# A change to a kernel

A Trainium2 kernel in Tile. Each change is traced through the code before it is run; then its result is given, and at the end why.

## The inputs

From the reference program:

~~~python
kernel_name = 'mk_seq_preln_d2_jaxref_r4_2d83eb'
~~~

The reference program's inputs, by name, type and shape:

~~~text
L0_attn_x: float32 [2, 1024, 512]
L0_attn_Wq: float32 [16, 512, 32]
L0_attn_bq: float32 [16, 32]
L0_attn_Wk: float32 [16, 512, 32]
L0_attn_bk: float32 [16, 32]
L0_attn_Wv: float32 [16, 512, 32]
L0_attn_bv: float32 [16, 32]
L0_attn_Wo: float32 [512, 512]
L0_attn_bo: float32 [512]
L0_ffn_gate_w: float32 [32, 512]
L0_ffn_w_gate_proj: float32 [32, 192, 512]
L0_ffn_w_up_proj: float32 [32, 192, 512]
L0_ffn_w_down_proj: float32 [32, 512, 192]
L1_attn_w_in: float32 [2048, 512]
L1_attn_w_param: float32 [2064, 512]
L1_attn_w_out: float32 [512, 1024]
L1_ffn_lut: float32 [16]
L1_ffn_gate_idx: int32 [1376, 512]
L1_ffn_up_idx: int32 [1376, 512]
L1_ffn_down_idx: int32 [512, 1376]
~~~

## The kernel

This version passes the check below. Parts that the changes do not touch are left out, as marked.

~~~python
from contextlib import ExitStack
from itertools import chain, islice
import concourse.bass as bass
import concourse.tile as tile
from concourse import mybir
from concourse._compat import with_exitstack
F32 = mybir.dt.float32
I32 = mybir.dt.int32
U32 = mybir.dt.uint32
BF16 = mybir.dt.bfloat16
AF = mybir.ActivationFunctionType
ALU = mybir.AluOpType
AX = mybir.AxisListType
PSUM = bass.MemoryType.PSUM
DRAM = bass.MemoryType.DRAM
P = 128
B, T, D = 2, 1024, 512
NT = B * T
NBLK = NT // P
NCC = D // P
# ... lines 21 to 25 left out
E, I, TOPK = 32, 192, 8
NPAIR = E // 2
NHC = 2 * I // P
TT = 512
# ... lines 30 to 34 left out
ROW = D + 1 + E
SH, SD, CT = 16, 64, 8
NHP = SH // 2
NCH = 8
ST = 128
NST = T // ST
NSEQ = ST // 64
SCH = ST // CT
FI, NLUT = 1376, 16
NFC = (FI + P - 1) // P
FTAIL = FI - (NFC - 1) * P
def _moments(nc, g, x_sb, blk, mv):
    stats = g["small"].tile([P, 6], F32, tag="ln_st", name="ln_st")
    nc.vector.bn_stats(stats, x_sb[:, blk, :])
    nc.vector.bn_aggr(mv, stats)
def _norms(nc, g, x_sb, blocks):
    n = len(blocks)
    mv = g["small"].tile([P, n, 2], F32, tag="ln_mv", name="ln_mv")
    for i, blk in enumerate(blocks):
        _moments(nc, g, x_sb, blk, mv[:, i, :])
    rstd = g["small"].tile([P, n], F32, tag="ln_rs", name="ln_rs")
    nc.scalar.activation(rstd, mv[:, :, 1], AF.Sqrt, bias=g["eps"])
    return mv, rstd
def _normed(nc, x_sb, i, blk, norms, pool, row):
    mv, rstd = norms
    xn = pool.tile([P, row[1]], F32, tag=row[0], name="ln_xn")[:, :D]
    nc.vector.tensor_scalar(
        xn, x_sb[:, blk, :], mv[:, i, 0:1], rstd[:, i : i + 1], ALU.subtract, ALU.mult
    )
    return xn
def _turn(nc, g, xn, blk, xnT, psum, tag):
    pt = psum.tile([P, NCC, P], F32, tag=tag, name="ln_pt")
    for cc in range(NCC):
        nc.tensor.transpose(pt[:, cc, :], xn[:, cc * P : (cc + 1) * P], g["ident"])
    nc.scalar.copy(xnT[:, :, blk * P : (blk + 1) * P], pt)
def _layer_norm(nc, g, x_sb, blocks, xnT, pool, psum, tag):
    norms = _norms(nc, g, x_sb, blocks)
    nc.vector.reciprocal(norms[1], norms[1])
    for i, blk in enumerate(blocks):
        xn = _normed(nc, x_sb, i, blk, norms, pool, ("ln_xn", D))
        _turn(nc, g, xn, blk, xnT, psum, tag)
class _Router:
    def __init__(self, tc, g, x_sb, a, pool, rows, acc, kept, left, ready):
        nc = tc.nc
        self.tc, self.g, self.x_sb, self.kept = tc, g, x_sb, kept
        self.pool, self.rows, self.acc, self.left, self.ready = pool, rows, acc, left, ready
        self.sent = [[[] for _ in range(TOPK)] for _ in range(B)]
# ... lines 82 to 87 left out
        self.before = pool.tile([P, P], F32, tag="before", name="before")
# ... lines 89 to 99 left out
        self.first = pool.tile([P, E], I32, tag="first", name="first")
        nc.gpsimd.iota(self.first, pattern=[[CAP, E]], base=1, channel_multiplier=0)
        self.last = pool.tile([P, E], I32, tag="last", name="last")
        nc.gpsimd.iota(self.last, pattern=[[CAP, E]], base=CAP, channel_multiplier=0)
        self.room = pool.tile([P, E], F32, tag="room", name="room")
    def count(self, more):
        s = self.pool.tile([P, E], F32, tag="earlier", name="earlier", bufs=3)
        if self.earlier is None:
            self.tc.nc.vector.tensor_copy(s, more)
        else:
            self.tc.nc.vector.tensor_tensor(s, self.earlier, more, ALU.add)
# ... lines 111 to 115 left out
    def second(self, bank):
        nc = self.tc.nc
        nc.vector.tensor_scalar(
            self.room, self.total(bank), -1.0, float(CAP), ALU.mult, ALU.add
        )
        nc.vector.tensor_scalar(self.room, self.room, float(BACK), None, ALU.min)
        self.earlier = None
    def route(self, blocks, wk, row_of, bank, apart=False):
# ... lines 124 to 128 left out
        mv = g["small"].tile([P, n, 2], F32, tag="ln_mv", name="ln_mv")
        for i, blk in enumerate(blocks):
            _moments(nc, g, x_sb, blk, mv[:, i, :])
            if apart and i + 1 < n:
                yield
        for to in (self.acc[0], self.kept):
# ... lines 135 to 138 left out
        rstd = g["small"].tile([P, n], F32, tag="ln_rs", name="ln_rs")
        nc.scalar.activation(rstd, mv[:, :, 1], AF.Sqrt, bias=g["eps"])
        yield
        nc.vector.reciprocal(rstd, rstd)
        xr = []
        logits = wk.tile([P, n, E], F32, tag="logits", name="logits")
        for i, blk in enumerate(blocks):
            row = row_of(blk)
            xr.append(row)
            nc.vector.tensor_scalar(
                row[:, :D], x_sb[:, blk, :], mv[:, i, 0:1], rstd[:, i : i + 1],
# ... lines 150 to 153 left out
        xT = []
        for row in xr:
# ... lines 156 to 158 left out
            xT.append(wk.tile([P, NCC, P], F32, tag="rt_xT", name="rt_xT", bufs=n))
            nc.scalar.copy(xT[-1], pt)
            yield
        pl = bank("l", [P, n, E])
        for i in range(n):
            for cc in range(NCC):
                nc.tensor.matmul(
                    pl[:, i, :], lhsT=xT[i][:, cc, :],
# ... lines 167 to 181 left out
        for i in range(n):
            more = self.earlier is not None
            nc.tensor.matmul(
                pp[:, i, :], lhsT=self.before, rhs=chosen[:, i, :], start=True, stop=not more
            )
            if more:
# ... lines 188 to 195 left out
        if behind:
            nc.vector.tensor_tensor(valid, pp, each(self.room), ALU.is_lt)
            nc.vector.tensor_tensor(valid, valid, chosen, ALU.mult)
            nc.vector.tensor_tensor(key, each(self.last), pp, ALU.subtract)
        else:
            nc.vector.scalar_tensor_tensor(valid, pp, float(CAP), chosen, ALU.is_lt, ALU.mult)
            nc.vector.tensor_tensor(key, pp, each(self.first), ALU.add)
# ... lines 203 to 221 left out
        nc.vector.reciprocal(den, den)
# ... lines 223 to 235 left out
    def send(self, routed, places, after=None):
        tc = self.tc
        blocks, xr, idx = routed
        for k in places:
            for i, blk in enumerate(blocks):
# ... lines 241 to 256 left out
    def finish(self, bank):
        nc = self.tc.nc
        more = self.pool.tile([P, E], F32, tag="more", name="more")
        nc.vector.tensor_tensor(more, self.total(bank), self.room, ALU.subtract)
        most = self.pool.tile([P, 1], F32, tag="most", name="most")
        nc.vector.tensor_reduce(most, more, AX.X, ALU.max)
# ... lines 263 to 267 left out
def _attention(tc, g, x_sb, a, router, gates, load_gates, make_experts):
    nc = tc.nc
    rows, acc, ready = router.rows, router.acc, router.ready
    with ExitStack() as ctx:
        wp = ctx.enter_context(tc.tile_pool(name="at_w", bufs=1, side="right"))
        ps_f = ctx.enter_context(tc.tile_pool(name="at_ps_f", bufs=2, space=PSUM))
# ... lines 274 to 276 left out
        wk = inner.enter_context(tc.tile_pool(name="at_wk", bufs=2))
        pp = inner.enter_context(tc.tile_pool(name="at_p", bufs=1))
        rp = inner.enter_context(tc.tile_pool(name="at_row", bufs=4))
        ps_s = inner.enter_context(tc.tile_pool(name="at_ps_s", bufs=4, space=PSUM))
# ... lines 281 to 290 left out
        def load_qk(n):
# ... lines 292 to 295 left out
            for t, c in zip(w[n], (0, 2 * I)):
# ... lines 297 to 309 left out
        for i in range(2):
            nc.scalar.dma_start(out=bvo[:, i, :], in_=a["bvo"][i].partition_broadcast(P))
# ... lines 312 to 316 left out
        def clear():
            for n in range(E * CAPB):
                yield rows[1 + n * P : 1 + (n + 1) * P, :], blank
            for n in range(NBLK + 1):
                yield acc[1][n * P : (n + 1) * P, :], blank[:, :D]
            yield acc[0][NT : NT + P, :], blank[:, :D]
        clearing = clear()
        def clear_some(n, after):
            for dst, src in islice(clearing, n):
                t = nc.sync.dma_start(out=dst, in_=src)
# ... lines 327 to 342 left out
        def normalise(b):
            for grp in range(TBLK // 4):
                blocks = range(b * TBLK + grp * 4, b * TBLK + grp * 4 + 4)
                norms = _norms(nc, g, x_sb, blocks)
                yield
                nc.vector.reciprocal(norms[1], norms[1])
                before = None
                for i, blk in enumerate(blocks):
                    xn = _normed(nc, x_sb, i, blk, norms, rp, ("row", ROW))
                    if before:
                        _turn(nc, g, *before, xnT, ps_f, "f")
                    before = xn, blk % TBLK
# ... lines 355 to 383 left out
        def project_qk(i):
            b, gi = divmod(i, NG)
# ... lines 386 to 388 left out
            for hf in range(2):
                tok = slice(hf * 512, (hf + 1) * 512)
                for s, (dst, wn) in enumerate(((q, "wq"), (k, "wk"))):
# ... lines 392 to 400 left out
                    for j in range(4):
                        r, to = j * DH, (j % 2) * 2 * DH
                        o = dst[to : to + DH, j // 2, tok]
# ... lines 404 to 417 left out
        room = 4
# ... lines 419 to 421 left out
        ):
            k0 = 0
            while k0 <= tb:
                if not room:
                    units.append([])
                    room = 4
                k1 = min(tb + 1, k0 + room)
                units[-1].append((tb, pr, k0, k1))
                room -= k1 - k0
                k0 = k1
        def maxima(i, psum, tag):
            q, k = qa[i % 2], ka[i % 2]
            mx = mxs[i] = g["small"].tile(
# ... lines 435 to 438 left out
            for unit in units:
                sp = [psum.tile([P, 512], F32, tag=tag, name="sp") for _ in range(2)]
                at = []
                c0 = 0
                for tb, pr, k0, k1 in unit:
# ... lines 444 to 455 left out
                for hh in range(2):
                    for (tb, pr, k0, k1), (c0, c1) in zip(unit, at):
# ... lines 458 to 492 left out
        division = iter(())
        def finish(i, qt, y):
# ... lines 495 to 503 left out
            sm = g["small"].tile([P, 16], F32, tag="sm", name="sm", bufs=2)
            nc.sync.dma_start(out=sm, in_=sums.rearrange("j (c f) -> (j c) f", f=16))
            yield
            nc.vector.reciprocal(sm, sm)
            nc.sync.dma_start(out=inv.rearrange("j (c f) -> (j c) f", f=16), in_=sm)
            rb = wk.tile([P, 2, 512], F32, tag="rb", name="rb", bufs=1)
            for j in range(4):
                r = (0, 96)[j % 2]
                nc.sync.dma_start(
                    out=rb[r : r + DH, j // 2, :], in_=inv[j].partition_broadcast(DH)
# ... lines 514 to 521 left out
        def scores(i, qt, kb):
# ... lines 523 to 525 left out
            for j in range(4):
                half = slice((j % 2) * 64, (j % 2) * 64 + 64)
                st = ps_s.tile([P, 512], F32, tag="s", name="st")
                nc.tensor.matmul(
                    st[:, c0:],
# ... lines 531 to 541 left out
                e = nc.scalar.activation(pT[:, c0:], st[:, c0:], AF.Exp)
# ... lines 543 to 579 left out
        def run(steps):
            for _ in steps:
                pass
        def route_first():
# ... lines 584 to 588 left out
            def routing():
                for blk in range(0, TBLK, 2):
                    while blk > 2 * len(sent) + 2:
                        yield
                    routed = yield from router.route([blk, blk + 1], wk, row_of, bank)
                    ready.append(router.send(routed, range(TOPK)))
                    yield
            def sending():
                for _ in range(TBLK // 2):
                    while not ready:
                        yield
                    yield from ready.pop(0)
                    sent.append(True)
            return routing(), sending()
        def route_last(y):
            experts = make_experts()
            psum = ctx.enter_context(tc.tile_pool(name="rt_ps", bufs=1, space=PSUM))
            router.mask = None
            experts.banks = {"g": (psum, "g", 3), "t": (psum, "t", 2), "o": (ps_f, "f", 2)}
            def bank(tag, shape):
                if tag == "t":
                    return psum.tile(shape, F32, tag="t", name="rt_t", bufs=2)
                return psum.tile(shape, F32, tag="p", name="rt_" + tag)
# ... lines 612 to 619 left out
            for i, blocks in enumerate(parts):
# ... lines 621 to 623 left out
            def go(r, n=1):
                for _ in range(n):
                    done = advance(routes[r])
                    if done:
                        routed[r] = done[0]
                        run(router.send(routed[r], range(places[r])))
            work = experts.ahead()
            next(work)
            router.second(bank)
# ... lines 633 to 654 left out
        def first_groups():
# ... lines 656 to 659 left out
            for u, _ in enumerate(maxima(0, ps_s, "s")):
# ... lines 661 to 665 left out
        def group(i, beside, sending):
            b, gi = divmod(i, NG)
# ... lines 668 to 670 left out
            more = maxima(i + 1, ps_f, "f") if follows else iter(())
            y = None
            blocks = [(qt, kb) for qt in range(2) for kb in range(4 * qt + 4)]
            made = []
            def one(n):
                nonlocal y
                qt, kb = blocks[n]
                if kb == 0:
                    y = [ps_y.tile([P, 512], F32, tag="y", name="y") for _ in range(2)]
                values(i, qt, kb, made[n], y)
            for n in range(0, len(blocks), 2):
                if n:
                    next(more, None)
                ps, e = scores(i, *blocks[n])
                made.append(ps)
                next(more, None)
                made.append(scores(i, *blocks[n + 1])[0])
                clear_some(8, e)
                if n not in (0, 2):
                    next(more, None)
                elif n == 0:
                    next(more, None)
# ... lines 693 to 698 left out
                if n in (4, 6):
                    next(more, None)
# ... lines 701 to 704 left out
                for _ in range(3):
                    next(sending, None)
            ahead = project_qk(i + 2) if i + 2 < ngr else iter(())
            if i + 2 == NG:
                run(beside)
            run(more)
            first, second = (fold(i + 1, hf) if follows else iter(()) for hf in range(2))
            next(first, None)
            next(ahead, None)
            run(first)
            next(second, None)
            one(len(blocks) - 1)
            for _ in range(2):
                next(ahead, None)
            run(second)
            run(ahead)
            next(division, None)
        ngr = B * NG
        ordered = {getattr(mybir.EngineType, n) for n in ("PE", "DVE", "Activation")}
        with tc.manual_schedule(engines=ordered):
            first_groups()
            beside, sending = iter(()), iter(())
            for i in range(ngr):
# ... lines 728 to 737 left out
                if i == NG - 1:
                    out = project_out(0, yT[0])
                    for _ in range(4):
# ... lines 741 to 745 left out
            for _ in sending:
# ... lines 747 to 751 left out
        with tc.manual_schedule(engines=ordered):
            return route_last(y)
def _look_up(tc, g, a, pool, lut, ffn_w):
# ... lines 755 to 757 left out
    for src, dst in (("gidx", "wg"), ("uidx", "wu")):
        for cc in range(NCC):
            for hf in range(2):
                cols = slice(hf * half, (hf + 1) * half)
                pieces.append((P, half, a[src][:, cc, cols], ffn_w[dst][:, cc, cols]))
    for fc in range(NFC - 1):
        pieces.append((P, D, a["didx"][:, fc, :], ffn_w["wd"][:, fc, :]))
    pieces.append((FTAIL, D, a["didx_tail"], ffn_w["wd_tail"]))
    def load(n, width, src, dst):
        idx = pool.tile([P, half], I32, tag="idx", name="idx", bufs=2)[:n, :width]
        nc.sync.dma_start(out=idx, in_=src)
        return idx
    def shorten(idx, n, width, src, dst):
# ... lines 771 to 773 left out
    idx = load(*pieces[0])
    yield
    short = shorten(idx, *pieces[0])
    for i, (n, width, src, dst) in enumerate(pieces):
        more = pieces[i + 1 : i + 2]
        acc = pool.tile([P, half], F32, tag="acc", name="acc", bufs=2)[:n, :width]
        for k in range(NLUT):
            if k == 0:
                nc.vector.tensor_scalar(
                    acc, short, float(k), lut[:n, k : k + 1], ALU.is_equal, ALU.mult
                )
            else:
                hit = pool.tile([P, half], BF16, tag="hit", name="hit", bufs=2)[:n, :width]
                nc.vector.tensor_scalar(hit, short, float(k), None, ALU.is_equal)
                nc.vector.scalar_tensor_tensor(
                    acc, hit, lut[:n, k : k + 1], acc, ALU.mult, ALU.add
                )
            if k == 1 and more:
                idx = load(*more[0])
            if k == NLUT - 2 and more:
                ahead = shorten(idx, *more[0])
            if k == NLUT - 1:
                nc.sync.dma_start(out=dst, in_=acc)
            yield
        if more:
            short = ahead
def _expert_gates(tc, a, loaded):
    nc = tc.nc
    HB = P // 2
    def load(e, pool, bufs):
        wgu = pool.tile([P, NCC, 2 * I], F32, tag="wgu", name="wgu", bufs=bufs)
        m, t = ((0, P), (HB, 0))[e % 2]
        for s, n in enumerate(("wg", "wu")):
            src = a[n][e // 2]
            c = e % 2 * I
            nc.sync.dma_start(
                out=wgu[:, :, s * P : (s + 1) * P], in_=src[:, :, c + m : c + m + P]
            )
            nc.sync.dma_start(
                out=wgu[:, :, 2 * P + s * HB : 2 * P + (s + 1) * HB],
                in_=src[:, :, c + t : c + t + HB],
            )
        loaded[e] = wgu
    return load
class _Experts:
    def __init__(self, tc, g, a, router, pools, gates, load_gates, loaded):
        self.tc, self.g, self.a, self.router = tc, g, a, router
        self.wk, self.dw = pools
# ... lines 822 to 828 left out
        self.xg, self.wds, self.turned, self.made = {}, {}, {}, {}
# ... lines 830 to 832 left out
        pool, tag, bufs = self.banks[kind]
# ... lines 834 to 838 left out
    def load_rows(self, p):
# ... lines 840 to 854 left out
        tc.declare_no_dep(
            got.ins, group="sent", keep=[s.ins for s in needed],
            reason="the others bring no row of this part",
# ... lines 858 to 860 left out
    def load_weights(self, n):
# ... lines 862 to 866 left out
        HB = P // 2
# ... lines 868 to 893 left out
    def gates(self, p, m):
        nc = self.tc.nc
        HB = P // 2
# ... lines 897 to 905 left out
        if m == 0:
# ... lines 907 to 909 left out
            self.made[p] = hT, hU, s
            self.first = nc.scalar.activation(s[:, :cols], pg, AF.Silu)
        elif m == 1:
            hT, hU, s = self.made[p]
            nc.vector.tensor_tensor(hT[:, :cols], s[:, :cols], pg, ALU.mult)
        else:
            hU = self.made[p][1]
            s = self.wk.tile([P, most], F32, tag="s", name="s", bufs=3)
            nc.scalar.activation(s[HB:, :cols], pg[:HB], AF.Silu)
# ... lines 919 to 922 left out
    def down(self, p):
# ... lines 924 to 926 left out
        HB, HD = P // 2, D // 2
        n = self.blocks(p)
        hT, hU, _ = self.made[p]
        wd, (_, tok, rw) = self.wds[self.order[p][0]], self.turned[p]
# ... lines 931 to 934 left out
        sums = [(j, o) for j, o, _, _ in pieces]
# ... lines 936 to 940 left out
        for j, o, cols, _ in pieces:
# ... lines 942 to 950 left out
        for j, o in sums:
# ... lines 952 to 955 left out
            nc.gpsimd.indirect_dma_start(
                out=self.router.acc[to][:, :],
# ... lines 958 to 961 left out
    def part(self, p):
# ... lines 963 to 978 left out
    def ahead(self):
# ... lines 980 to 1002 left out
    def rest(self, sends, fetch):
        tc, a = self.tc, self.a
        nc = tc.nc
        with ExitStack() as ctx:
            def pool(name, bufs, space=None):
                kw = {} if space is None else {"space": space}
                return ctx.enter_context(
                    tc.tile_pool(name=name, bufs=bufs, reuse_waits="tile", **kw)
# ... lines 1011 to 1019 left out
            def send(k):
                for routed, places in sends:
                    if places == [k]:
                        for _ in self.router.send(routed, places, self.first):
                            pass
# ... lines 1025 to 1030 left out
            for p in range(2, len(self.order)):
                n, back = self.order[p]
                for i, _ in enumerate(self.part(p)):
                    if i == 0 and not back and n + 1 < TOPK:
                        send(n + 1)
                    if p > 4:
                        for _ in range(1 + back + (i < 1 + (not back))):
                            next(look_up, None)
                if back and n >= TOPK:
                    got = next(fetch, None)
                    if got:
                        _after(tc, got, self.first)
            self.down(len(self.order) - 1)
            for _ in chain(look_up, fetch):
                pass
def _left_over(tc, g, kept, a, left, acc):
    nc = tc.nc
    with ExitStack() as ctx:
        wp = ctx.enter_context(tc.tile_pool(name="ex_w", bufs=1))
        wk = ctx.enter_context(tc.tile_pool(name="ex_wk", bufs=1))
# ... lines 1051 to 1068 left out
        for tt in range(NTT):
            blocks = range(TT // P)
            tok = slice(tt * TT, (tt + 1) * TT)
# ... lines 1072 to 1074 left out
            nc.sync.dma_start(out=sums, in_=acc[tok, :].rearrange("(n p) d -> p n d", p=P))
            xnT = wk.tile([P, NCC, TT], F32, tag="xnT", name="xnT")
            norms = _norms(nc, g, x, blocks)
            nc.vector.reciprocal(norms[1], norms[1])
            for i, blk in enumerate(blocks):
                xn = _normed(nc, x, i, blk, norms, wk, ("ln_xn", D))
                _turn(nc, g, xn, i, xnT, ps_o, "o")
            for pair in range(NPAIR):
                w = {}
                for n, m in (("wg", 2 * I), ("wu", 2 * I), ("wd", D)):
# ... lines 1085 to 1088 left out
                nc.scalar.dma_start(out=rw[:, 0, :], in_=e0.partition_broadcast(P))
                nc.scalar.dma_start(out=rw[: P // 2, 1, :], in_=e0.partition_broadcast(P // 2))
                nc.scalar.dma_start(out=rw[P // 2 :, 1, :], in_=e1.partition_broadcast(P // 2))
                nc.scalar.dma_start(out=rw[:, 2, :], in_=e1.partition_broadcast(P))
                hT = wk.tile([P, NHC, TT], F32, tag="hT", name="hT")
                for c in range(NHC):
                    pg = ps_g.tile([P, TT], F32, tag="g", name="pg")
                    pu = ps_u.tile([P, TT], F32, tag="u", name="pu")
                    for dst, n in ((pg, "wg"), (pu, "wu")):
                        for cc in range(NCC):
                            nc.tensor.matmul(
                                dst,
# ... lines 1101 to 1106 left out
                    nc.scalar.activation(s, pg, AF.Silu)
                    nc.gpsimd.tensor_tensor(s, s, rw[:, c, :], ALU.mult)
                    nc.vector.tensor_tensor(hT[:, c, :], s, pu, ALU.mult)
                for j, blk in enumerate(blocks):
# ... lines 1111 to 1117 left out
            nc.sync.dma_start(out=acc[tok, :].rearrange("(n p) d -> p n d", p=P), in_=sums)
def _state_space(tc, g, a, w, acc, x3, then, big, last):
    nc = tc.nc
    HB = P // 2
    NROW = B * SCH
    with ExitStack() as ctx:
        def pool(name, bufs, space=None):
            kw = {} if space is None else {"space": space}
            return ctx.enter_context(
                tc.tile_pool(name=name, bufs=bufs, reuse_waits="tile", **kw)
            )
        one = pool("ss_one", 1)
        xp = pool("ss_x", 2)
        wk = pool("ss_wk", 2)
        ps_f = pool("ss_ps_f", 2, PSUM)
        ps_t = pool("ss_ps_t", 2, PSUM)
        ps_c = pool("ss_ps_c", 1, PSUM)
        dr = pool("ss_dr", 3, DRAM)
        tri, wdt = w["tri"], w["wdt"]
        mask = one.tile([P, P], F32, tag="mask", name="mask")
# ... lines 1138 to 1144 stand in the diff
            for b in range(B):
# ... lines 1146 to 1157 stand in the diff
            yield
            t = xT[st] = xp.tile([P, NCC, B, ST], F32, tag="xT", name="xT")
            for b in range(B):
                xn = wk.tile([P, D], F32, tag="xn", name="xn")
                nc.vector.tensor_scalar(
                    xn, x[:, b, :], mv[:, b, 0:1], rstd[:, b : b + 1],
                    ALU.subtract, ALU.mult,
                )
                pt = ps_t.tile([P, NCC, P], F32, tag="t", name="xn_ps")
                for cc in range(NCC):
                    nc.tensor.transpose(pt[:, cc, :], xn[:, cc * P : (cc + 1) * P], g["ident"])
                nc.scalar.copy(t[:, :, b, :], pt)
            yield
            pd = ps_t.tile([P, B, SH], F32, tag="t", name="dt_ps")
# ... lines 1172 to 1174 left out
                        pd[:, b, :], lhsT=t[:, cc, b, :], rhs=wdt[:, cc, :],
                        start=cc == 0, stop=cc == NCC - 1,
                    )
            dt = wk.tile([P, B, SH], F32, tag="dt", name="dt", bufs=1)
            nc.vector.tensor_copy(dt, pd)
            dt_rows = dr.tile([B, ST, SH], F32, tag="dt_rows", name="dt_rows")
            nc.sync.dma_start(out=dt_rows.rearrange("b p h -> p b h"), in_=dt)
            d = wk.tile([NROW, P], F32, tag="d", name="d", bufs=1)
# ... lines 1183 to 1188 stand in the diff
            nc.scalar.activation(d, d, AF.Exp)
            nc.scalar.activation(d, d, AF.Ln, bias=1.0)
            nc.vector.tensor_scalar(neg, neg, 0.0, None, ALU.min)
            la = wk.tile([NROW, P], F32, tag="la", name="la", bufs=1)
            def order(ap):
                return ap.rearrange("n (t h) -> n h t", t=CT)
            nc.vector.tensor_tensor(
                la.rearrange("n (h t) -> n h t", t=CT), order(neg), order(d), ALU.subtract
            )
            yield
            pt = ps_t.tile([P, NROW], F32, tag="t", name="la_ps")
# ... lines 1200 to 1202 left out
            pc = ps_t.tile([P, P + NROW], F32, tag="t", name="cs_ps")
            nc.tensor.matmul(pc[:NROW, :P], lhsT=laT, rhs=tri, start=True, stop=True)
            nc.tensor.matmul(pc[:, P:], lhsT=tri, rhs=laT, start=True, stop=True)
            c = csT[st] = wk.tile([P, NROW], F32, tag="csT", name="csT", bufs=3)
            nc.vector.tensor_copy(c, pc[:, P:])
            nc.vector.tensor_copy(la, pc[:NROW, :P])
            rows = cs_rows[st] = dr.tile([B, NSEQ, NCH, P], F32, tag="cs_rows", name="cs_rows")
            nc.sync.dma_start(out=rows.rearrange("b s c p -> (b s c) p"), in_=la)
            yield
        def features(st):
            f = ft[st] = {}
            def group(wn, c0):
                pf = ps_f.tile([P, B, ST], F32, tag="f", name="pf")
                for cc in range(NCC):
                    nc.tensor.matmul(
                        pf, lhsT=w[wn][:, cc, c0 : c0 + P], rhs=xT[st][:, cc],
                        start=cc == 0, stop=cc == NCC - 1,
                    )
                return pf
            for n, wn in (("b", "wb"), ("c", "wc"), ("x", "win")):
                f[n] = big.tile([P, SCH, SH, CT], F32, tag="ft_" + n, name="ft_" + n)
                for hp in range(NHP):
                    pf = group(wn, hp * P)
                    for b in range(B):
                        for h2 in range(2):
                            dst = f[n][b * HB : (b + 1) * HB, :, 2 * hp + h2, :]
# ... lines 1229 to 1235 stand in the diff
                    yield
                f[n] = f[n].rearrange("p c h t -> p c (h t)")
            gate[st] = big.tile([P, B, NHP, ST], F32, tag="gate", name="gate")
            for hp in range(NHP):
                pf = group("win", SH * SD + hp * P)
                if hp % 2:
                    nc.vector.tensor_copy(gate[st][:, :, hp, :], pf)
                else:
                    nc.scalar.copy(gate[st][:, :, hp, :], pf)
# ... lines 1245 to 1258 stand in the diff
                nc.tensor.transpose(pt[:, 1, s, :], f["x"][:, s * NCH + c, :], g["ident"])
            bx = wk.tile([P, 2, NSEQ, B, SD], F32, tag="bx", name="bx")
            nc.scalar.copy(bx.rearrange("p k s b d -> p k s (b d)"), pt)
            dec = wk.tile([P, NSEQ, B, P], F32, tag="dec", name="dec")
            for s, b, r in rows_of(c):
                nc.vector.scalar_tensor_tensor(
                    dec[:, s, b], csb[:, s, b], csT[st][:, r : r + 1], mask,
# ... lines 1266 to 1271 stand in the diff
                for s in range(NSEQ):
                    nc.gpsimd.tensor_tensor(
                        xd[:, s], bx[:, 1, s],
                        dec[:, s, :, P - 1 : P].to_broadcast([P, B, SD]), ALU.mult,
                    )
            if c > 0:
                ec = wk.tile([P, NSEQ, P], F32, tag="ec", name="ec")
                for b in range(B):
                    half = slice(b * HB, (b + 1) * HB)
# ... lines 1281 to 1287 stand in the diff
            ps_cb = [
                ps_c.tile([P, NSEQ, P], F32, tag=f"cb{b}", name=f"cb{b}") for b in range(B)
            ]
            for s in range(NSEQ):
                for b in range(B):
                    half = slice(b * HB, (b + 1) * HB)
                    ch = s * NCH + c
                    nc.tensor.matmul(
                        ps_cb[b][:, s, :], lhsT=f["b"][half, ch, :], rhs=f["c"][half, ch, :],
                        start=True, stop=True,
                    )
            wgt = wk.tile([P, NSEQ, B, P], F32, tag="wgt", name="wgt")
            for b in range(B):
                nc.vector.tensor_tensor(wgt[:, :, b, :], ps_cb[b], dec[:, :, b, :], ALU.mult)
            return wgt
        state = [None]
        def products(k, bx, xd, cd, ec, wgt):
            st, c = divmod(k, NCH)
            last = c == NCH - 1
            if not last:
                ps_st = ps_c.tile([P, NSEQ, SD], F32, tag="st", name="ps_st")
                for s in range(NSEQ):
                    for b in range(B):
                        nc.tensor.matmul(
                            ps_st[b * HB : (b + 1) * HB, s, :],
                            lhsT=bx[:, 0, s, b, :], rhs=xd[:, s, b, :],
                            start=True, stop=True,
                        )
            ps_y = ps_c.tile([P, NSEQ, P], F32, tag="y", name="ps_y")
            first = {}
            for s in range(NSEQ):
                for b in range(B):
                    m = nc.tensor.matmul(
                        ps_y[b * HB : (b + 1) * HB, s, :],
                        lhsT=bx[:, 1, s, b, :], rhs=wgt[:, s, b, :],
                        start=s == 0, stop=c == 0 and s == NSEQ - 1,
                    )
                    if s:
                        _after(tc, m, first[b], mybir.DependencyClass.NoSync)
                    first.setdefault(b, m)
            if c > 0:
                for s in range(NSEQ):
                    for b in range(B):
                        half = slice(b * HB, (b + 1) * HB)
                        m = nc.tensor.matmul(
                            ps_y[half, s, :], lhsT=state[0][half, s, :], rhs=cd[half, s, :],
                            start=False, stop=s == NSEQ - 1,
                        )
            if not last:
                new = wk.tile([P, NSEQ, SD], F32, tag="state", name="state")
                if c == 0:
                    nc.vector.tensor_copy(new, ps_st)
                else:
                    for s in range(NSEQ):
                        nc.vector.scalar_tensor_tensor(
                            new[:, s, :], state[0][:, s, :], ec[:, s, P - 1 : P],
# ... lines 1344 to 1346 left out
            for b in range(B):
# ... lines 1348 to 1350 left out
                for h2 in range(2):
                    gt = gate[st][h2 * HB : (h2 + 1) * HB, b].rearrange(
                        "p h (s c t) -> p s c h t", c=NCH, t=CT
                    )[:, :, c]
                    nc.vector.tensor_tensor(gt, y[:, :, :, h2, :], gt, ALU.mult)
        def project_out(st):
            for b in range(B):
                po = ps_t.tile([P, D], F32, tag="t", name="so")
                for hp in range(NHP):
                    nc.tensor.matmul(
                        po, lhsT=gate[st][:, b, hp, :], rhs=w["wout"][:, hp, :],
                        start=hp == 0, stop=hp == NHP - 1,
                    )
                x = xs[st][:, b, :]
                nc.vector.tensor_tensor(x, x, po, ALU.add)
                r = block(st, b) * P
                nc.sync.dma_start(out=x3[r : r + P, :], in_=x)
                yield
# ... lines 1369 to 1411 stand in the diff
    def __init__(self, tc, g, x3, out, big):
        self.tc, self.g, self.x3, self.out, self.big = tc, g, x3, out, big
        self.hT, self.xT = {}, {}
    def rows(self, fc):
        return FTAIL if fc == NFC - 1 else P
    def tokens(self, tt):
        return [b * TBLK + 2 * tt + i for i in range(2) for b in range(B)]
    def load(self, x, blocks):
        for j, blk in enumerate(blocks):
            self.tc.nc.sync.dma_start(
                out=x[:, j, :], in_=self.x3[blk * P : (blk + 1) * P, :]
            )
    def room(self, tt):
        self.xT[tt] = self.big.tile([P, NCC, TT], F32, tag="gate", name="f_xT")
        self.hT[tt] = [
            self.big.tile([P, 4, TT], F32, tag=f"ft_{n}", name="f_hT") for n in "bcx"
        ]
    def unit(self, tt, fc, pool, tag):
        nc = self.tc.nc
# ... lines 1431 to 1437 stand in the diff
                    start=cc == 0, stop=cc == NCC - 1,
                )
        s = pool.tile([P, TT], F32, tag=tag, name="s")
        nc.scalar.activation(s[:n, :], p[0][:n, :], AF.Silu)
# ... lines 1442 to 1465 stand in the diff
        with ExitStack() as ctx:
            def pool(name, bufs, space=None):
                kw = {} if space is None else {"space": space}
                return ctx.enter_context(
                    tc.tile_pool(name=name, bufs=bufs, reuse_waits="tile", **kw)
                )
            wk = pool("ff_wk", 2)
            self.banks = [(pool("ff_ps_g", 2, PSUM), "g"), (pool("ff_ps_u", 2, PSUM), "u")]
            ps_o = pool("ff_ps_o", 2, PSUM)
            ps_t = pool("ff_ps_t", 2, PSUM)
            wd = self.weights[2]
            def rows_of(tt):
                x = wk.tile([P, TT // P, D], F32, tag="x", name="x")
                self.load(x, self.tokens(tt))
                return x
            def normalise(tt):
                x = rows_of(tt)
                self.room(tt)
                _layer_norm(nc, g, x, range(TT // P), self.xT[tt], wk, ps_t, "t")
                return x
            def down(tt, x):
                for j, blk in enumerate(self.tokens(tt)):
                    po = ps_o.tile([P, D], F32, tag="o", name="po")
                    for fc in range(NFC):
                        n = self.rows(fc)
                        nc.tensor.matmul(
                            po, lhsT=self.hT[tt][fc // 4][:n, fc % 4, j * P : (j + 1) * P],
                            rhs=wd[:n, fc, :], start=fc == 0, stop=fc == NFC - 1,
                        )
                    nc.vector.tensor_tensor(x[:, j, :], x[:, j, :], po, ALU.add)
                    nc.sync.dma_start(
                        out=self.out[blk * P : (blk + 1) * P, :], in_=x[:, j, :]
                    )
            x = rows_of(0)
# ... lines 1500 to 1506 stand in the diff
                if tt + 1 < NTT:
                    x = normalise(tt + 1)
            down(*pending)
@with_exitstack
def kernel_body(ctx: ExitStack, tc: tile.TileContext, a: dict, out: bass.AP):
    nc = tc.nc
    const = ctx.enter_context(tc.tile_pool(name="const", bufs=1))
    small = ctx.enter_context(tc.tile_pool(name="small", bufs=4))
    dram = ctx.enter_context(tc.tile_pool(name="dram", bufs=1, space=DRAM))
# ... lines 1516 to 1520 left out
    nc.scalar.dma_start(out=lut, in_=a["lut"][0].partition_broadcast(P))
    g = {
        "small": small, "eps": eps, "ident": ident, "lut": lut,
    }
    rows = dram.tile([1 + E * CAP + NT * TOPK, ROW], F32, tag="rows", name="rows")
    acc = [dram.tile([NT + P, D], F32, tag=f"acc{i}", name=f"acc{i}") for i in range(2)]
    kept = dram.tile([NT, D], F32, tag="kept", name="kept")
    x3 = dram.tile([NT, D], F32, tag="x3", name="x3")
    ffn_w = {
        "wg": dram.tile([P, NCC, FI], F32, tag="f_wg", name="f_wg"),
        "wu": dram.tile([P, NCC, FI], F32, tag="f_wu", name="f_wu"),
# ... lines 1532 to 1535 left out
    first = ExitStack()
    pool = first.enter_context(tc.tile_pool(name="route", bufs=1))
    with tc.tile_pool(name="tokens", bufs=1, side="right") as tok:
        x_sb = tok.tile([P, NBLK, D], F32, tag="x", name="x_sb")
        router = _Router(tc, g, x_sb, a, pool, rows, acc, kept, left, [])
        gates = first.enter_context(tc.tile_pool(name="se_w", bufs=1))
        loaded = {}
        load_gates = _expert_gates(tc, a, loaded)
        def make_experts():
            pools = [
                first.enter_context(tc.tile_pool(name=n, bufs=1, reuse_waits="tile"))
# ... lines 1547 to 1551 left out
    second = ExitStack()
    wo = second.enter_context(
        tc.tile_pool(name="ss_wo", bufs=1, side="right", reuse_waits="tile")
    )
    third = ExitStack()
    wf = third.enter_context(
        tc.tile_pool(name="ss_wf", bufs=1, side="right", reuse_waits="tile")
# ... lines 1559 to 1570 left out
        yield nc.sync.dma_start(out=w["wout"], in_=a["wout"])
        yield nc.sync.dma_start(out=w["tri"], in_=a["consts"][:, 1, :])
        yield nc.sync.dma_start(out=w["wdt"], in_=a["wdt"])
    with tc.manual_schedule(
        engines={getattr(mybir.EngineType, n) for n in ("PE", "DVE", "Activation")}
# ... lines 1576 to 1578 left out
    first.close()
    with tc.If(some > 0):
        _left_over(tc, g, kept, a, left, acc[0])
    def last_weights():
        third.close()
        lw = second.enter_context(
            tc.tile_pool(name="ff_w", bufs=1, side="right", reuse_waits="tile")
        )
        wg = lw.tile([P, NCC, FI], F32, tag="wg", name="wg")
        wu = lw.tile([P, NCC, FI], F32, tag="wu", name="wu")
        for c in range(0, FI, 688):
            for t, n in ((wg, "wg"), (wu, "wu")):
                nc.sync.dma_start(out=t[:, :, c : c + 688], in_=ffn_w[n][:, :, c : c + 688])
        wd = lw.tile([P, NFC, D], F32, tag="wd", name="wd")
        nc.sync.dma_start(out=wd[:, : NFC - 1, :], in_=ffn_w["wd"])
        nc.sync.dma_start(out=wd[:FTAIL, NFC - 1, :], in_=ffn_w["wd_tail"])
# ... lines 1595 to 1601 stand in the diff
    import numpy as np
    head, tok = np.divmod(np.arange(P), CT)
    time = tok * SH + head
    tri = (time[:, None] <= time[None, :]).astype(np.float32)
    strict = (time[:, None] > time[None, :]).astype(np.float32)
    causal = np.triu(np.full((P, P), F32_MIN, np.float32), k=1)
    return np.ascontiguousarray(
        np.stack([np.eye(P, dtype=np.float32), tri, strict, causal], axis=1)
    )
def layout(inputs):
# ... lines 1612 to 1622 left out
    out = {
# ... lines 1624 to 1634 left out
        "wg": experts(i["L0_ffn_w_gate_proj"]),
        "wu": experts(i["L0_ffn_w_up_proj"]),
# ... lines 1637 to 1650 left out
def kernel(**inputs):
# ... lines 1652 to 1654 left out
    from concourse import mybir as _mybir
    from concourse.bass_utils import run_bass_kernel_spmd as _run
# ... lines 1657 to 1668 left out
~~~

## The check

Each version is built for the chip and then run in the instruction-level simulator with its race detector on. The run must end, and the outputs must be finite and agree with the reference within bounds. A version can fail by a data race, a semaphore race, a deadlock, NaN or inf, wrong values, a read of memory that it has not written, or a refusal by the build. The simulator fills memory that was never written with NaN and refuses most reads of bytes that still belong to an earlier tile. Tile gives a tile its slot at its first write; tiles of one tag take their slots in the order in which the code first writes them, while other ready work may be reordered; a deadlock over slots is found when the kernel is built.

## Change 1, to the kernel above

~~~diff
--- before.py
+++ after.py
@@ -1138,7 +1138,8 @@
         nc.vector.tensor_scalar(mask, tri, 1.0, 1e30, ALU.subtract, ALU.mult)
         def block(st, b):
             return (b * T + st * ST) // P
-        xs, xT, cs_rows, csT, gate, ft = {}, {}, {}, {}, {}, {}
+        xs, xT, cs_rows, csT, gate, ft, csbs = {}, {}, {}, {}, {}, {}, {}
+        busy = [False]
         def prepare(st):
             x = xs[st] = xp.tile([P, B, D], F32, tag="x", name="x", bufs=3)
             part = wk.tile([P, B, D], F32, tag="part", name="part", bufs=1)
@@ -1146,12 +1147,13 @@
                 r = slice(block(st, b) * P, (block(st, b) + 1) * P)
                 nc.sync.dma_start(out=x[:, b, :], in_=acc[0][r, :])
                 nc.sync.dma_start(out=part[:, b, :], in_=acc[1][r, :])
+            yield
             mv = g["small"].tile([P, B, 2], F32, tag="ln_mv", name="ln_mv")
             for b in range(B):
                 nc.vector.tensor_tensor(x[:, b, :], x[:, b, :], part[:, b, :], ALU.add)
-                stats = g["small"].tile([P, 6], F32, tag="ln_st", name="ln_st")
-                nc.vector.bn_stats(stats, x[:, b, :])
-                nc.vector.bn_aggr(mv[:, b, :], stats)
+                _moments(nc, g, x, b, mv[:, b, :])
+                if b == 0:
+                    yield
             rstd = g["small"].tile([P, B], F32, tag="ln_rs", name="ln_rs")
             nc.scalar.activation(rstd, mv[:, :, 1], AF.Sqrt, bias=g["eps"])
             nc.vector.reciprocal(rstd, rstd)
@@ -1183,6 +1185,7 @@
             nc.sync.dma_start(
                 out=d, in_=dt_rows.rearrange("b (n t) h -> (b n) (t h)", t=CT)
             )
+            yield
             neg = wk.tile([NROW, P], F32, tag="neg", name="neg", bufs=1)
             nc.vector.tensor_scalar(neg, d, -1.0, None, ALU.mult)
             nc.vector.tensor_tensor(d, d, neg, ALU.min)
@@ -1229,7 +1232,7 @@
                             src = pf[h2 * HB : (h2 + 1) * HB, b, :].rearrange(
                                 "p (c t) -> p c t", t=CT
                             )
-                            if h2 == 0:
+                            if h2 == 0 and not busy[0]:
                                 nc.scalar.copy(dst, src)
                             else:
                                 nc.vector.tensor_copy(dst, src)
@@ -1245,14 +1248,18 @@
                 yield
         def rows_of(c):
             return [(s, b, b * SCH + s * NCH + c) for s in range(NSEQ) for b in range(B)]
+        def load(k):
+            if k < NST * NCH:
+                st, c = divmod(k, NCH)
+                csb = csbs[k] = wk.tile([P, NSEQ, B, P], F32, tag="csb", name="csb", bufs=3)
+                for s in range(NSEQ):
+                    nc.sync.dma_start(
+                        out=csb[:, s], in_=cs_rows[st][:, s, c, :].partition_broadcast(P)
+                    )
         def begin(k):
             st, c = divmod(k, NCH)
             f = ft[st]
-            csb = wk.tile([P, NSEQ, B, P], F32, tag="csb", name="csb", bufs=3)
-            for s in range(NSEQ):
-                nc.sync.dma_start(
-                    out=csb[:, s], in_=cs_rows[st][:, s, c, :].partition_broadcast(P)
-                )
+            csb = csbs.pop(k)
             pt = ps_t.tile([P, 2, NSEQ, P], F32, tag="t", name="bx_ps")
             for s in range(NSEQ):
                 nc.tensor.transpose(pt[:, 0, s, :], f["b"][:, s * NCH + c, :], g["ident"])
@@ -1266,6 +1273,7 @@
                     ALU.subtract, ALU.min,
                 )
             nc.scalar.activation(dec, dec, AF.Exp)
+            yield
             xd = cd = ec = None
             if c < NCH - 1:
                 xd = wk.tile([P, NSEQ, B, SD], F32, tag="xd", name="xd")
@@ -1281,7 +1289,8 @@
                     nc.scalar.activation(ec[half], csb[half, :, b, :], AF.Exp)
                 cd = wk.tile([P, NSEQ, P], F32, tag="cd", name="cd")
                 nc.gpsimd.tensor_tensor(cd, f["c"][:, c :: NCH, :], ec, ALU.mult)
-            return bx, dec, xd, cd, ec
+            made[k] = bx, dec, xd, cd, ec
+        made = {}
         def weights(k, dec):
             st, c = divmod(k, NCH)
             f = ft[st]
@@ -1369,43 +1378,59 @@
         def step(it, n=1):
             for _ in range(n):
                 next(it, None)
-        for st in range(2):
-            for _ in prepare(st):
-                pass
-        for _ in features(0):
+        first, second, feats = prepare(0), prepare(1), features(0)
+        for of, n in ((first, 1), (second, 1), (first, 3), (feats, 4), (first, 1), (feats, 3),
+                      (second, 1), (feats, 2), (second, 1), (feats, 1), (first, 1), (feats, 4),
+                      (first, 1), (second, 1), (feats, 4), (second, 1), (feats, 5), (second, 1),
+                      (feats, 4), (second, 1), (feats, 6)):
+            step(of, n)
+        load(0)
+        load(1)
+        for _ in begin(0):
             pass
-        begun = begin(0)
-        wgt = weights(0, begun[1])
+        wgt = weights(0, made[0][1])
+        ahead = iter(())
         for st in range(NST):
             lasts = iter(())
             if st == NST - 1:
                 last.weights = then()
                 last.banks = [(ps_f, "f"), (ps_f, "f")]
-                lasts = last.begin(wk, ps_t)
-            nc.scalar.activation(gate[st], gate[st], AF.Silu)
+                lasts = last.begin(wk, xp, ps_t)
             feats = features(st + 1) if st + 1 < NST else iter(())
             out = project_out(st - 1) if st else iter(())
-            ahead = prepare(st + 2) if st + 2 < NST else iter(())
             for c in range(NCH):
                 k = st * NCH + c
                 more = k + 1 < NST * NCH
-                if c < NCH - 1:
-                    nxt = begin(k + 1)
+                nxt = begin(k + 1) if more else iter(())
+                load(k + 2)
+                busy[0] = c == 0
+                if c == 0:
+                    nc.scalar.activation(gate[st], gate[st], AF.Silu)
+                if c == 2:
+                    step(ahead)
+                    ahead = prepare(st + 2) if st + 2 < NST else iter(())
+                if c == 3:
+                    step(ahead)
+                step(feats)
+                if c in (4, 5, 6):
+                    step(ahead)
+                step(nxt)
+                step(lasts, (1, 1, 2, 2, 1, 1, 1, 1)[c])
+                step(feats)
+                step(nxt)
                 if c < 2:
                     step(out)
-                step(lasts, (1, 0, 2, 2, 1, 1, 1, 1)[c])
-                step(feats, 2)
-                if c >= 4:
+                if c in (4, 7):
                     step(ahead)
                 step(feats)
-                if c == NCH - 1 and more:
-                    nxt = begin(k + 1)
-                bx, dec, xd, cd, ec = begun
+                bx, dec, xd, cd, ec = made.pop(k)
                 products(k, bx, xd, cd, ec, wgt)
                 if more:
-                    wgt = weights(k + 1, nxt[1])
-                    begun = nxt
+                    wgt = weights(k + 1, made[k + 1][1])
+                if c > 2:
+                    step(lasts)
                 step(feats)
+                busy[0] = False
         for _ in project_out(NST - 1):
             step(lasts)
 class _FeedForward:
@@ -1431,7 +1456,9 @@
         wg, wu, _ = self.weights
         n = self.rows(fc)
         p = [q.tile([P, TT], F32, tag=k, name="p" + k) for q, k in self.banks]
-        for dst, w in zip(p, (wg, wu)):
+        for i, (dst, w) in enumerate(zip(p, (wg, wu))):
+            if i:
+                yield
             for cc in range(NCC):
                 nc.tensor.matmul(
                     dst[:n, :], lhsT=w[:, cc, fc * P : fc * P + n], rhs=self.xT[tt][:, cc, :],
@@ -1442,24 +1469,28 @@
         nc.vector.tensor_tensor(
             self.hT[tt][fc // 4][:n, fc % 4, :], s[:n, :], p[1][:n, :], ALU.mult
         )
-    def begin(self, wk, psum):
+    def begin(self, wk, xp, psum):
         nc, g = self.tc.nc, self.g
+        x = [
+            wk.tile([P, B, D], F32, tag="part", name="part", bufs=1),
+            xp.tile([P, B, D], F32, tag="x", name="x", bufs=3),
+        ]
         for i in range(2):
-            x = wk.tile([P, B, D], F32, tag="part", name="part", bufs=1)
-            self.load(x, self.tokens(0)[2 * i : 2 * i + 2])
-            norms = _norms(nc, g, x, range(B))
-            yield
-            if i == 0:
-                self.room(0)
-            nc.vector.reciprocal(norms[1], norms[1])
+            self.load(x[i], self.tokens(0)[2 * i : 2 * i + 2])
+        yield
+        norms = [_norms(nc, g, x[i], range(B)) for i in range(2)]
+        yield
+        self.room(0)
+        for i in range(2):
+            nc.vector.reciprocal(norms[i][1], norms[i][1])
             for b in range(B):
-                xn = _normed(nc, x, b, b, norms, wk, ("xn", D))
+                xn = _normed(nc, x[i], b, b, norms[i], wk, ("xn", D))
                 _turn(nc, g, xn, 2 * i + b, self.xT[0], psum, "t")
             yield
         self.done = 0
         for fc in range(NFC):
             self.done = fc + 1
-            self.unit(0, fc, wk, "xn")
+            yield from self.unit(0, fc, wk, "xn")
             yield
     def rest(self):
         tc, g, nc = self.tc, self.g, self.tc.nc
@@ -1500,7 +1531,8 @@
             pending = None
             for tt in range(NTT):
                 for fc in range(0 if tt else self.done, NFC):
-                    self.unit(tt, fc, wk, "s")
+                    for _ in self.unit(tt, fc, wk, "s"):
+                        pass
                 if pending is not None:
                     down(*pending)
                 pending = (tt, x)
@@ -1595,7 +1627,10 @@
         return wg, wu, wd
     big = second.enter_context(tc.tile_pool(name="ss_big", bufs=2, reuse_waits="tile"))
     last = _FeedForward(tc, g, x3, out, big)
-    _state_space(tc, g, a, w, acc, x3, last_weights, big, last)
+    with tc.manual_schedule(
+        engines={getattr(mybir.EngineType, n) for n in ("PE", "DVE", "Activation")}
+    ):
+        _state_space(tc, g, a, w, acc, x3, last_weights, big, last)
     last.rest()
     second.close()
 def _constants():
~~~

### Trace

1. The hunks, in order.
- `csbs` and `busy` are new names.
- `prepare` gains yields after its loads, after b=0 and after the `d` load; `_moments` replaces the inline statistics.
- `features` moves the h2==0 copies to the vector engine while `busy[0]` is set.
- `load(k)` takes the `csb` DMAs out of `begin`, which becomes a generator filling `made`.
- The driver interleaves generators with hand-written step counts.
- `unit` becomes a generator with a yield between its gate and up matmuls.
- `last.begin` takes `xp`, uses tags "part" and "x", and has a new yield layout.
- `rest` drains each `unit`.
- `_state_space` runs under `manual_schedule` for PE, DVE and Activation.

2. Does the opening list finish `prepare(0)`, `prepare(1)` and `features(0)`? `prepare` now has seven yields: loads, b=0, rstd, xT, `d` load, `la`, `cs_rows`. The list gives `first` 1+3+1+1+1 = 7 and `second` seven single steps. `features` has 3·8 yields for b, c, x and 8 for gate, 32 in all; the list gives 4+3+2+1+4+4+5+4+6 = 33. Features start after `first` reached 4, so `xT[0]` exists. All three complete.

3. Can "part" (bufs=1) block that opening? `second`'s first step issues DMAs into "part" before `first` has added its own. They wait for `first`'s two vector adds, which depend only on `first`'s own loads. The statistics and transposes of `first` need nothing from `second`. There is no cycle.

4. Is `prepare(st+2)` complete in time? Steps in loop st: c=3 gives 1; c=4 gives 2 and 3; c=5 gives 4; c=6 gives 5; c=7 gives 6. The seventh falls in loop st+1 at c==2, by `step(ahead)` before `ahead` is replaced. `cs_rows[st+2]` is first wanted by `load(k + 2)` at c=6 of loop st+1, so it exists. Segment 1 writes `xs[st+2]` in the slot of `xs[st-1]` (bufs=3), last used by `project_out(st-1)`, stepped at c=0 and 1. `xT[st+2]` reuses the slot of `xT[st]`, whose readers ended one loop before.

5. Is `features(st+1)` ahead of its readers? There are four `step(feats)` per c, 32 per loop. At c=7 the first `step(nxt)` follows feature step 29; x was written by step 24 and rearranged in step 25. The last gate group is step 32, and the Silu on the gate comes at the next c==0, before `products`. In order.

6. `begin` and `csb`: `load(0)` and `load(1)` precede `begin(0)`; iteration k loads k+2 and consumes `csbs.pop(k+1)`. At most two `csb` tiles remain needed against bufs=3. `step(nxt)` runs twice, and the second call reaches `made[k] = ...` and ends. For k=63 `nxt` is empty, `load(65)` is guarded and `more` is false. `made.pop(k)` always finds its key. Tiles dec, bx, xd, cd and ec of k and k+1 fit two slots.

7. Could the fixed engine order deadlock on PSUM? Each "t" tile that is visible is drained in the segment that writes it: xn_ps by `nc.scalar.copy`, dt_ps and cs_ps by `tensor_copy`, bx_ps by `nc.scalar.copy`, so by `tensor_tensor`, and the ln_pt that `last.begin` makes through `_turn` by `nc.scalar.copy`. The la_ps drain is left out. In loop 7 `features` is empty, so only `unit` uses tag "f". Its gate tile may stay undrained across the yield, while the up tile takes the second slot. No cycle is visible.

8. The busy copies: a vector `tensor_copy` from PSUM to fp32 SBUF is the form the h2==1 branch uses, and the Trainium skill's PSUM page lets VectorE read PSUM. Legal.

9. Buffers of `last.begin` in loop 7: "part" was last read by `prepare(7)`; the "x" tile is the ninth of its tag and takes the slot of `xs[5]`, finished by `project_out(5)` in loop 6. `self.room(0)` takes the older gate and ft slots, those of st=6. It runs at c=2, after `project_out(6)` at c=0 and 1. These reuses are ordered.

10. How far does `lasts` run? Yields of `last.begin`: after the loads (1), after the norms (2), and inside `for i in range(2)` (3 and 4). Then each fc costs two: the inner `if i: yield` and the outer `yield`. Thus unit fc ends its gate half at step 5+2·fc and is finished at step 6+2·fc.

11. Steps given: `(1, 1, 2, 2, 1, 1, 1, 1)[c]` sums to 10. `if c > 2: step(lasts)` adds five, for c = 3 to 7, making 15. `for _ in project_out(NST - 1): step(lasts)` runs its body once per yield, B = 2 times. Total 17.

12. Step 17 is 5+2·6, so it stops at the inner yield of unit 6. Units 0 to 5 are complete. For unit 6 only the four gate matmuls were issued; the up matmuls, the Silu and the multiply into `hT` lie behind the yield. Does anything resume it? `lasts` is a local of `_state_space`, which returns after that loop, and all driver lines are in the diff. Nothing resumes it.

13. Does `rest` repeat unit 6? `self.done = fc + 1` is executed before `yield from self.unit(0, fc, wk, "xn")`, so done is 7. `rest` runs `for fc in range(0 if tt else self.done, NFC)`, which is 7, 8, 9, 10 for tt=0. In the old code `unit` was not a generator, so done could never count an unfinished unit; now it can. Unit 6 is skipped.

14. What is then read? Unit 6 would write `self.hT[0][6 // 4][:n, 6 % 4, :]`, that is `hT[0][1][:, 2, :]`, part of a tile of tag ft_c. Units 4, 5 and 7 write slices 0, 1 and 3 of that tile. `down(0, x)` runs all fc from 0 to 10 and reads `self.hT[tt][fc // 4][:n, fc % 4, ...]` as `lhsT`, slice 2 included. Those bytes were written under an earlier ft_c tile, the C features of st=6, and never under this one.

15. Weighing. The slots, orders and counts of steps 2 to 9 close. The dropped half of unit 6 does not: it follows from plain counts, is independent of the schedule, and `down` certainly reads the slice. Under the stated check most reads of bytes still belonging to an earlier tile are refused before values can be compared. If it were not refused, block 0's sums would include stale data and come out wrong. The forecast is a read of another tile's data, with some remaining chance of a refusal by the builder or wrong values.

Verdict before the run: it reads memory that it has not written, or goes out of bounds (chance of passing: 4 in 100).

### Result

The version read memory that it had not written, or went out of bounds.

~~~text
RuntimeError: Attempt to read data for sbuf tensor f_hT_23422 (id: 3355) accessed memory that's potentially conflicting with
  - ft_c_21969 (line 1226, id: 3196)
~~~

## Trying a fix

Steps 10 to 14 found this fault: `f_hT_23422` is `hT[0][1]`, whose slice 2 the suspended unit 6 never wrote, and `ft_c_21969` is the earlier tile there. The repair must supply the eighteenth step; moving `self.done` instead would repeat the gate matmuls.

~~~diff
--- before.py
+++ after.py
@@ -1434,4 +1434,5 @@
         for _ in project_out(NST - 1):
             step(lasts)
+        step(lasts)
 class _FeedForward:
     def __init__(self, tc, g, x3, out, big):
~~~

Step 18 resumes unit 6 and ends at its outer yield, so `self.done` is 7 with units 0 to 6 whole, and `rest` supplies 7 to 10. Every slice that `down` reads is then written. No tile is added: unit 6 drains the two "f" banks it already asked for, before the pools close. What remains is a race or wrong values that the refused read hid; the slots checked in the trace make that unlikely. Chance of passing: 88 in 100.

The patched version passed the check.

The run confirms that the eighteenth step closes the fault; the patched version was not run on a chip. It is a cure, and of the change nothing is given up. "No tile is added" is false: the resumed half of `unit` also requests `s` of tag "xn". `self.done = fc + 1` still precedes the work, so another edit of the step counts could skip a unit again; that line is the other place to mend. Set after the `yield from`, it would leave `done` at 6, and `rest` would run unit 6 whole (not run), so "must supply the eighteenth step" is too strong.

## Why change 1 failed

The rule that decides comes from the code: `rest` starts at `self.done`, so at the hand-over `done` may count only finished units. Before the change `unit` was a plain function, and one step of `lasts` ran it whole, so a caller could stop after any step that ran a unit.

On a chip, `down` would multiply leftover features for the 512 tokens of tt=0 and give wrong output (not run).

The trace in hindsight. Steps 10 to 14 decided it, and their counts hold. Step 15 names too little: `tokens(0)` gives four blocks, so stale data would reach the sums of all four, not only "block 0's sums". The patched version passes with the opening list, the `ahead` schedule, the `csb` slots and the busy copies unchanged, so the doubts of steps 2 to 9 raise no objection in the check. Step 7 rested partly on the left-out drain of `la_ps`; that pass settles its build-time deadlock doubt. Step 15's alternative, stale values in the result, was not run.

To carry over. When a helper becomes a generator and a caller advances it by fixed step counts, count the yields against the steps to its last resumption, and check that any progress counter, where it is read, counts only finished work.
